# First full raw-Bass version of a fused transformer layer: layernorm, rotary causal attention with split-precision scores, and an fp8-rounded gated FFN, in two hand-synchronised phases

A Trainium2 kernel in raw Bass, reviewed for correctness before it was run.

## The reference

~~~python
import numpy as np
import jax
import jax.numpy as jnp
def _softmax(x, axis=-1):
    return jax.nn.softmax(x, axis=axis)
def _gelu(x):
    return jax.nn.gelu(x, approximate=True)
def _silu(x):
    return jax.nn.silu(x)
def _sigmoid(x):
    return jax.nn.sigmoid(x)
def _layernorm(x, axis=-1, eps=1e-05):
    m = jnp.mean(x, axis=axis, keepdims=True)
    v = jnp.var(x, axis=axis, keepdims=True)
    return (x - m) / jnp.sqrt(v + eps)
def _scatter_add(tgt, idx, src, axis=0):
    return tgt.at[idx].add(src)
def _segment_sum(src, seg, n):
    return jax.ops.segment_sum(src, seg, n)
kernel_name = 'mk_prb_d1_jaxref_r8_ec47f4'
def setup_inputs(seed: int=0):
    np.random.seed(seed)
    _w = jnp.asarray
    def _L0_attn_setup():
        import jax, jax.numpy as jnp
        import numpy as np
        import math
        N_HEADS = 16
        def _rope_cache(seq_len, head_dim, dtype):
            half = head_dim // 2
            inv_freq = 1.0 / 10000.0 ** (jnp.arange(half, dtype=jnp.float32) / half)
            t = jnp.arange(seq_len, dtype=jnp.float32)
            freqs = jnp.einsum('t,f->tf', t, inv_freq)
            cos = jnp.repeat(jnp.cos(freqs), 2, axis=-1).astype(dtype)
            sin = jnp.repeat(jnp.sin(freqs), 2, axis=-1).astype(dtype)
            return (cos, sin)
        def _rotate_half(x):
            x1 = x[..., ::2]
            x2 = x[..., 1::2]
            return jnp.stack((-x2, x1), axis=-1).reshape(x.shape)
        key = jax.random.key(seed)
        ks = jax.random.split(key, 5)
        B, T, D = (2, 256, 256)
        s = 1.0 / math.sqrt(D)
        return {'x': jax.random.normal(ks[0], (B, T, D), dtype=jnp.float32), 'Wq': jax.random.normal(ks[1], (D, D), dtype=jnp.float32) * s, 'Wk': jax.random.normal(ks[2], (D, D), dtype=jnp.float32) * s, 'Wv': jax.random.normal(ks[3], (D, D), dtype=jnp.float32) * s, 'Wo': jax.random.normal(ks[4], (D, D), dtype=jnp.float32) * s}
    _L0_attn_in = _L0_attn_setup()
    def _L0_ffn_setup():
        import jax, jax.numpy as jnp
        import numpy as np
        BF16 = jnp.bfloat16
        E4M3 = jnp.float8_e4m3fn
        FEATURES = 256
        HIDDEN = 1024
        B, S = (4, 256)
        def _qdot(x, w, out_dtype=BF16):
            return jnp.dot(x.astype(E4M3), w.astype(E4M3), preferred_element_type=out_dtype)
        key = jax.random.key(seed)
        k1, k2, k3 = jax.random.split(key, 3)
        x = jax.random.normal(k1, (B, S, FEATURES), dtype=BF16)
        w_gating = jax.random.normal(k2, (2, FEATURES, HIDDEN), dtype=jnp.float32) / np.sqrt(FEATURES)
        w_linear = jax.random.normal(k3, (HIDDEN, FEATURES), dtype=jnp.float32) / np.sqrt(HIDDEN)
        return {'x': x, 'w_gating': w_gating, 'w_linear': w_linear}
    _L0_ffn_in = _L0_ffn_setup()
    _d = {'L0_attn_x': _L0_attn_in['x'], 'L0_attn_Wq': _L0_attn_in['Wq'], 'L0_attn_Wk': _L0_attn_in['Wk'], 'L0_attn_Wv': _L0_attn_in['Wv'], 'L0_attn_Wo': _L0_attn_in['Wo'], 'L0_ffn_w_gating': _L0_ffn_in['w_gating'], 'L0_ffn_w_linear': _L0_ffn_in['w_linear']}
    _x0 = _d['L0_attn_x']
    _d['L0_attn_x'] = jax.random.normal(jax.random.fold_in(jax.random.key(seed), 1), (4, 512, 256), dtype=_x0.dtype)
    del _x0
    return _d
def reference(L0_attn_x, L0_attn_Wq, L0_attn_Wk, L0_attn_Wv, L0_attn_Wo, L0_ffn_w_gating, L0_ffn_w_linear):
    def _L0_attn_ref(x, Wq, Wk, Wv, Wo):
        import jax, jax.numpy as jnp
        import numpy as np
        import math
        N_HEADS = 16
        def _rope_cache(seq_len, head_dim, dtype):
            half = head_dim // 2
            inv_freq = 1.0 / 10000.0 ** (jnp.arange(half, dtype=jnp.float32) / half)
            t = jnp.arange(seq_len, dtype=jnp.float32)
            freqs = jnp.einsum('t,f->tf', t, inv_freq)
            cos = jnp.repeat(jnp.cos(freqs), 2, axis=-1).astype(dtype)
            sin = jnp.repeat(jnp.sin(freqs), 2, axis=-1).astype(dtype)
            return (cos, sin)
        def _rotate_half(x):
            x1 = x[..., ::2]
            x2 = x[..., 1::2]
            return jnp.stack((-x2, x1), axis=-1).reshape(x.shape)
        B, T, D = x.shape
        H = N_HEADS
        hd = D // H
        def proj(W):
            return (x @ W.T).reshape(B, T, H, hd).transpose(0, 2, 1, 3)
        q, k, v = (proj(Wq), proj(Wk), proj(Wv))
        cos, sin = _rope_cache(T, hd, x.dtype)
        q = q * cos + _rotate_half(q) * sin
        k = k * cos + _rotate_half(k) * sin
        att = jnp.einsum('bhqd,bhkd->bhqk', q, k) / math.sqrt(hd)
        mask = jnp.triu(jnp.full((T, T), -jnp.inf, dtype=att.dtype), k=1)
        att = jax.nn.softmax(att + mask, axis=-1)
        out = jnp.einsum('bhqk,bhkd->bhqd', att, v)
        out = out.transpose(0, 2, 1, 3).reshape(B, T, D)
        return out @ Wo.T
    def _L0_ffn_ref(x, w_gating, w_linear):
        import jax, jax.numpy as jnp
        import numpy as np
        BF16 = jnp.bfloat16
        E4M3 = jnp.float8_e4m3fn
        FEATURES = 256
        HIDDEN = 1024
        B, S = (4, 256)
        def _qdot(x, w, out_dtype=BF16):
            return jnp.dot(x.astype(E4M3), w.astype(E4M3), preferred_element_type=out_dtype)
        ff_gate = _qdot(x, w_gating[0])
        gate_value = jax.nn.gelu(ff_gate)
        ff1 = _qdot(x, w_gating[1])
        activations = gate_value * ff1
        outputs = _qdot(activations, w_linear)
        return outputs
    x = L0_attn_x
    xn = _layernorm(x, axis=-1)
    x = x + _L0_attn_ref(xn, L0_attn_Wq, L0_attn_Wk, L0_attn_Wv, L0_attn_Wo) + _L0_ffn_ref(xn, L0_ffn_w_gating, L0_ffn_w_linear)
    return x
_drawn_inputs = setup_inputs
def setup_inputs(seed=0):
    import zlib
    import numpy as np
    out = dict(_drawn_inputs(seed))
    spreads = {}
    factors = {}
    for name, (base, spread) in spreads.items():
        noise = np.random.default_rng([zlib.crc32(name.encode()), seed]).standard_normal(out[name].shape)
        drawn = base * np.exp(spread * noise) if base else spread * noise
        out[name] = jnp.asarray(drawn.astype(out[name].dtype))
    for name, factor in factors.items():
        out[name] = (out[name] * factor).astype(out[name].dtype)
    return out
~~~

## The kernel

A first version; none has passed the check yet.

The kernel computes x + attention(LN(x)) + FFN(LN(x)) for four batches in two phases, each engine running its own loop and ordered only by hand-written semaphores with initial credits. Phase A normalises, projects QKV, applies the rotary table, runs the FFN with e4m3 rounding of the gated product done by adding and subtracting a large power-of-two multiple, and spills high and low float32r parts of q and k to DRAM. Phase B loads those parts as 64-row stacks and computes causal scores once for the row maxima. It then recomputes them transposed with the negated maximum folded in as two extra contraction rows, so that exp, PV and the output projection follow directly. Scratch for preparation, phase A and phase B shares the same SBUF bytes.

~~~python
from contextlib import ExitStack
import numpy as np
import concourse.bass as bass
from concourse import mybir
ALU = mybir.AluOpType
ACT = mybir.ActivationFunctionType
AX = mybir.AxisListType
F32, F32R, BF16 = mybir.dt.float32, mybir.dt.float32r, mybir.dt.bfloat16
FP8, U16, U32 = mybir.dt.float8e4, mybir.dt.uint16, mybir.dt.uint32
P = 128
B, T, D = 4, 512, 256
H, HD = 16, 16
F = 1024
TT = T // P
C = D // P
FM = F // P
HG = 4
G = H // HG
MROW = 4 * HD
SCALE = HD ** -0.5
EPS = 1e-5
NEG = -1e30
ROUND = 1.5 * 2.0 ** 20
TINY = 2.0 ** -6
UNITS = [(3, h, 1) for h in range(4)] + [(2, h, 1) for h in range(4)] + [(1, 0, 2), (1, 2, 2), (0, 0, 4)]
NU = len(UNITS)
def width(tile):
    return P * (tile + 1)
def build(nc, x, wq, wk, wv, wo, w_gating, w_linear, rope, out):
    with ExitStack() as ctx:
        def sb(name, shape, dt=F32, at=ctx):
            return at.enter_context(nc.sbuf_tensor(name, shape, dt))
        def sem(name):
            return ctx.enter_context(nc.semaphore(name))
        q_scr = nc.dram_tensor("q_scr", [B, C, 8, 2, HD, T], F32, kind="Internal").ap()
        k_scr = nc.dram_tensor("k_scr", [B, C, 8, 3, HD, T], F32, kind="Internal").ap()
        m_scr = nc.dram_tensor("m_scr", [G, 2, HG, T], F32, kind="Internal").ap()
        res = sb("res", [P, B * TT, D])
        v_all = sb("v_all", [P, B * C, TT, P])
        attn = sb("attn", [P, C, TT, P])
        attn_t = sb("attn_t", [P, C, P])
        y_out = sb("y_out", [P, TT, D])
        w_qkv_t = sb("w_qkv_t", [P, C, 3 * D])
        w_o_t = sb("w_o_t", [P, C, D])
        w_gu8 = sb("w_gu8", [P, 2, C, F], BF16)
        w_dn8 = sb("w_dn8", [P, FM, D], BF16)
        ident = sb("ident", [P, P])
        ident_b = sb("ident_b", [P, P], BF16)
        mask_b = sb("mask_b", [P, P], BF16)
        rope_sb = sb("rope_sb", [P, TT, 32])
        zeros = sb("zeros", [2, HG * T])
        q_st = [sb(f"q_st{g}", [P, HG, T], F32R) for g in range(G)]
        k_st = [sb(f"k_st{g}", [P, HG, T], F32R) for g in range(G)]
        stats = sb("stats", [P, B * TT, 6])
        mean_var = sb("mean_var", [P, B * TT, 2])
        rstd = sb("rstd", [P, B * TT])
        half = sb("half", [P, B * TT])
        with ExitStack() as prep:
            w_raw = [sb(f"w_raw{n}", [P, C, D], at=prep) for n in range(4)]
            w_gu = sb("w_gu", [P, 2, C, F], at=prep)
            w_dn = sb("w_dn", [P, FM, D], at=prep)
            w_mag = [sb(f"w_mag{n}", [P, F], at=prep) for n in range(2)]
            w_big = [sb(f"w_big{n}", [P, F], at=prep) for n in range(2)]
        with ExitStack() as pa:
            hl = sb("hl", [P, 2, 4, T], F32R, at=pa)
            xn = sb("xn", [P, TT, D], at=pa)
            xn_t = sb("xn_t", [P, C, T], at=pa)
            xn_t8 = sb("xn_t8", [P, C, T], FP8, at=pa)
            rot1 = [sb(f"rot1_{n}", [P, 2 * D], at=pa) for n in range(2)]
            rot2 = [sb(f"rot2_{n}", [P, 2 * D], at=pa) for n in range(2)]
            qk = [sb(f"qk{n}", [P, 2 * D], at=pa) for n in range(2)]
            gate = [sb(f"gate{n}", [P, T], BF16, at=pa) for n in range(2)]
            prod = [sb(f"prod{n}", [P, T], BF16, at=pa) for n in range(2)]
            mag = [sb(f"mag{n}", [P, T], BF16, at=pa) for n in range(2)]
            big = [sb(f"big{n}", [P, T], BF16, at=pa) for n in range(2)]
            summed = [sb(f"summed{n}", [P, T], at=pa) for n in range(2)]
            act8 = sb("act8", [P, FM, T], BF16, at=pa)
        with ExitStack() as pb:
            probs = {t: sb(f"probs{t}", [P, HG, width(t)], at=pb) for t in range(TT)}
            v_st = [sb(f"v_st{n}", [P, TT, HG, 32], at=pb) for n in range(2)]
            pv_sb = sb("pv_sb", [P, T], at=pb)
            m_t = sb("m_t", [2 * HG, T], F32R, at=pb)
            m_neg = [sb(f"m_neg{n}", [P, TT, HG], at=pb) for n in range(2)]
            m_parts = [sb(f"m_parts{n}", [P, TT, 2, HG], F32R, at=pb) for n in range(2)]
            denom = [sb(f"denom{n}", [P, TT, HG], at=pb) for n in range(2)]
        def ps(name, shape):
            return ctx.enter_context(nc.psum_tensor(name, shape, F32))
        bank = [ps(f"bank{n}", [P, 512])[:] for n in range(3)]
        pair = ps("pair", [P, 2, 512])
        bank += [pair[:, 0, :], pair[:, 1, :]]
        bank += [ps(f"bank{n}", [P, 512])[:] for n in range(5, 8)]
        s_x, s_w = sem("x_loaded"), [sem(f"w_loaded{n}") for n in range(4)]
        s_gu, s_dn, s_rope = sem("w_gu_loaded"), sem("w_dn_loaded"), sem("rope_loaded")
        s_const = sem("consts_made")
        s_cpool = sem("pool_const_step")
        s_wt, s_wtc = sem("w_turned"), sem("w_turned_copied")
        s_wstep, s_wbig, s_w8 = sem("w_round_step"), sem("w_round_summed"), sem("w_rounded")
        s_zero = sem("fixed_rows_set")
        s_stat0, s_stat, s_rstd, s_lnp = sem("ln_sums"), sem("ln_stats"), sem("rstd_ready"), sem("ln_pool_step")
        s_xn, s_xt, s_xte, s_x8 = sem("xn_ready"), sem("xn_turned"), sem("xn_t_ready"), sem("xn_t8_ready")
        s_qkv, s_rot, s_ve = sem("qkv_done"), sem("rotary_products"), sem("v_copied")
        s_qk, s_qkt, s_hi, s_lo = sem("qk_ready"), sem("qk_turned"), sem("hi_ready"), sem("lo_ready")
        s_ga, s_up, s_gel, s_prod = sem("gate_done"), sem("up_done"), sem("gelu_done"), sem("product_done")
        s_pst, s_sum, s_a8 = sem("product_step"), sem("round_summed"), sem("act8_ready")
        s_down, s_res = sem("down_done"), sem("res_done")
        s_scr = sem("parts_stored")
        s_stk = [sem(f"stack_loaded{g}") for g in range(G)]
        s_ml = [sem(f"max_loaded{g}") for g in range(G)]
        s_mst = sem("max_stored")
        s_s1, s_s1r = sem("s1_done"), sem("s1_reduced")
        s_mh, s_m = sem("max_hi_ready"), sem("max_parts_ready")
        s_mt, s_mte = sem("max_turned"), sem("max_turned_copied")
        s_s2, s_exp, s_sel = sem("s2_done"), sem("exp_done"), sem("probs_masked")
        s_vz, s_vs = sem("v_stack_set"), sem("v_stack_ready")
        s_pv, s_pve = sem("pv_done"), sem("pv_copied")
        s_ot, s_den, s_norm = sem("pv_turned"), sem("denominator_ready"), sem("attn_ready")
        s_at, s_ate, s_y, s_ye, s_out = (sem("attn_turned"), sem("attn_t_ready"), sem("wo_done"),
                                         sem("y_ready"), sem("out_stored"))
        def w_chunk(n):
            return w_gu[:, n // 2, n % 2, :] if n < 4 else w_dn[:, 4 * (n - 4):4 * (n - 3), :].rearrange(
                "p m d -> p (m d)")
        def w8_chunk(n):
            return w_gu8[:, n // 2, n % 2, :] if n < 4 else w_dn8[:, 4 * (n - 4):4 * (n - 3), :].rearrange(
                "p m d -> p (m d)")
        out_t = out.rearrange("b (t p) d -> b p t d", p=P)
        def store_y(sp, i):
            sp.wait_ge(s_ye, TT * i + TT)
            sp.dma_start(out_t[bass.ds(i, 1)].rearrange("b p t d -> (b p) t d"), y_out[:]).then_inc(s_out, 16)
        block = ctx.enter_context(nc.Block())
        @block.sync
        def _(sp):
            for s, credit in ((s_xt, TT), (s_qkt, 2), (s_down, TT), (s_prod, 2), (s_a8, 2), (s_qk, 2),
                              (s_res, 2), (s_scr, 160), (s_s1r, 3), (s_exp, 3), (s_pv, 1), (s_norm, 1),
                              (s_out, 16)):
                sp.sem_inc(s, credit)
            xr = x.rearrange("b (t p) d -> p (b t) d", p=P)
            for b in range(B):
                sp.dma_start(res[:, b * TT:(b + 1) * TT, :], xr[:, b * TT:(b + 1) * TT, :]).then_inc(s_x, 16)
                sp.wait_ge(s_x, 16 * (b + 1))
            sp.dma_start(w_gu[:], w_gating.rearrange("g (c p) f -> p g c f", p=P)).then_inc(s_gu, 16)
            sp.dma_start(w_dn[:], w_linear.rearrange("(m p) d -> p m d", p=P)).then_inc(s_dn, 16)
            with sp.Fori(0, B) as i:
                sp.wait_ge(s_hi, TT * i + TT)
                sp.wait_ge(s_lo, TT * i + TT)
                for c in range(C):
                    for n in range(2):
                        sp.dma_start(q_scr[bass.ds(i, 1), c, :, n],
                                     hl[:, n, c, :].bitcast(F32)).then_inc(s_scr, 16)
                    for n in range(3):
                        sp.dma_start(k_scr[bass.ds(i, 1), c, :, n],
                                     hl[:, n % 2, C + c, :].bitcast(F32)).then_inc(s_scr, 16)
                sp.wait_ge(s_scr, 160 * i + 320)
            def load_stacks(i, g):
                c, h0 = g // 2, HG * (g % 2)
                b = bass.ds(i, 1)
                src_q = q_scr[b, c, h0:h0 + HG].rearrange("b h a d t -> (b a d) h t")
                src_k = k_scr[b, c, h0:h0 + HG].rearrange("b h a d t -> (b a d) h t")
                for n in range(2):
                    sp.dma_start(q_st[g][32 * n:32 * n + 32].bitcast(F32), src_q).then_inc(s_stk[g], 16)
                    sp.dma_start(k_st[g][32 * n:32 * n + 32].bitcast(F32),
                                 src_k[HD * n:HD * n + 32]).then_inc(s_stk[g], 16)
                sp.dma_start(q_st[g][MROW:MROW + 2].bitcast(F32),
                             zeros[:].rearrange("r (h t) -> r h t", h=HG)).then_inc(s_stk[g], 16)
            def store_max(n, g):
                sp.wait_ge(s_mte, n + 1)
                sp.dma_start(m_scr[g].rearrange("a h t -> (a h) t"), m_t[:].bitcast(F32)).then_inc(s_mst, 16)
                sp.wait_ge(s_mst, 16 * n + 16)
                sp.dma_start(q_st[g][MROW:MROW + 2].bitcast(F32), m_scr[g]).then_inc(s_ml[g], 16)
            sp.wait_ge(s_zero, 2)
            for g in range(3):
                load_stacks(0, g)
            store_max(0, 0)
            def step(i, g, last=False):
                n = G * i + g
                if not (last and g > 0):
                    sp.wait_ge(s_s2, NU * n + 1)
                    load_stacks(i + (g + 3) // G, (g + 3) % G)
                if not (last and g == G - 1):
                    store_max(n + 1, (g + 1) % G)
            with sp.Fori(0, B - 1) as i:
                for g in range(G):
                    step(i, g)
                store_y(sp, i)
            for g in range(G):
                step(B - 1, g, last=True)
            store_y(sp, B - 1)
            sp.wait_ge(s_out, 16 * B + 16)
        @block.gpsimd
        def _(pool):
            pool.memset(ident[:], 0.0).then_inc(s_cpool, 1)
            pool.memset(mask_b[:], 0.0).then_inc(s_cpool, 1)
            pool.wait_ge(s_cpool, 2)
            pool.affine_select(ident[:], ident[:], [[-1, P]], ALU.not_equal, 1.0,
                               base=0, channel_multiplier=1).then_inc(s_cpool, 1)
            pool.affine_select(mask_b[:], mask_b[:], [[-1, P]], ALU.is_ge, NEG,
                               base=0, channel_multiplier=1).then_inc(s_const, 1)
            pool.wait_ge(s_cpool, 3)
            pool.tensor_copy(ident_b[:], ident[:]).then_inc(s_const, 1)
            for g in range(G):
                pool.memset(q_st[g][MROW:P].bitcast(F32), 0.0)
                last = pool.memset(k_st[g][MROW:P].bitcast(F32), 0.0)
            last.then_inc(s_cpool, 1)
            pool.memset(zeros[:], 0.0).then_inc(s_zero, 1)
            pool.wait_ge(s_cpool, 4)
            for g in range(G):
                last = pool.memset(k_st[g][MROW:MROW + 2].bitcast(F32), 1.0)
            last.then_inc(s_zero, 1)
            pool.memset(half[:], -0.5).then_inc(s_lnp, 1)
            pool.wait_ge(s_stat, B * TT)
            pool.tensor_scalar(rstd[:], mean_var[:, :, 1], EPS, None, ALU.add).then_inc(s_lnp, 1)
            pool.wait_ge(s_lnp, 2)
            pool.tensor_tensor(rstd[:], rstd[:], half[:], ALU.pow).then_inc(s_rstd, 1)
            for n in range(6):
                pool.wait_ge(s_wbig, n + 1)
                pool.tensor_tensor(w8_chunk(n), w_chunk(n), w_big[n % 2][:], ALU.subtract).then_inc(s_w8, 1)
            with pool.Fori(0, B) as i:
                for k in range(TT):
                    pool.wait_ge(s_rot, TT * i + k + 1)
                    pool.wait_ge(s_qkt, TT * i + k + 1)
                    pool.tensor_tensor(qk[k % 2][:], rot1[k % 2][:], rot2[k % 2][:],
                                       ALU.add).then_inc(s_qk, 1)
                    for m in (2 * k, 2 * k + 1):
                        pool.wait_ge(s_sum, FM * i + m + 1)
                        pool.wait_ge(s_down, TT * i + TT)
                        pool.tensor_tensor(act8[:, m, :], summed[m % 2][:], big[m % 2][:],
                                           ALU.subtract).then_inc(s_a8, 1)
            pool.wait_ge(s_scr, 160 * B + 160)
            for n in range(2):
                pool.memset(v_st[n][:], 0.0).then_inc(s_vz, 1)
            pool.wait_ge(s_vz, 2)
            for n in range(2):
                pool.memset(v_st[n][:, :, :, HD:HD + 1], 1.0).then_inc(s_vz, 1)
            def load_v(i, g):
                src = v_all[:, bass.ds(C * i + g // 2, 1), :, 64 * (g % 2):64 * (g % 2) + 64]
                pool.tensor_copy(v_st[g % 2][:, :, :, 0:HD],
                                 src.rearrange("p o t (h d) -> p (o t) h d", h=HG)).then_inc(s_vs, 1)
            def select(n, tile, upto):
                pool.wait_ge(s_exp, NU * n + upto + 3)
                diag = probs[tile][:, :, 0:P]
                pool.affine_select(diag, diag, [[0, HG], [1, P]], ALU.is_ge, 0.0,
                                   base=0, channel_multiplier=-1).then_inc(s_sel, 1)
            pool.wait_ge(s_vz, 4)
            load_v(0, 0)
            def step(i, g, last=False):
                n = G * i + g
                if not (last and g == G - 1):
                    pool.wait_ge(s_pv, n + 1)
                    load_v(i + (g + 1) // G, (g + 1) % G)
                for tile, upto in ((3, 4), (2, 8), (1, 10), (0, 11)):
                    select(n, tile, upto)
            with pool.Fori(0, B - 1) as i:
                for g in range(G):
                    step(i, g)
            for g in range(G):
                step(B - 1, g, last=True)
        @block.scalar
        def _(act):
            for n, w in enumerate((wq, wk, wv, wo)):
                act.dma_start(w_raw[n][:], w.rearrange("(c p) i -> p c i", p=P)).then_inc(s_w[n], 16)
            act.dma_start(rope_sb[:], rope).then_inc(s_rope, 16)
            for n in range(4):
                act.wait_ge(s_wt, n + 1)
                dst = w_qkv_t[:, :, n * D:(n + 1) * D] if n < 3 else w_o_t[:]
                act.copy(dst, bank[n].rearrange("p (c o) -> p c o", c=C)).then_inc(s_wtc, 1)
            with act.Fori(0, B) as i:
                act.wait_ge(s_xt, TT * i + 2 * TT)
                act.copy(xn_t[:], pair[:]).then_inc(s_xte, 1)
                def gelu(m):
                    act.wait_ge(s_ga, FM * i + m + 1)
                    act.wait_ge(s_prod, FM * i + m + 1)
                    src = bank[3] if m % 2 == 0 else bank[5]
                    act.activation(gate[m % 2][:], src[:], ACT.Gelu_apprx_tanh).then_inc(s_gel, 1)
                def hi(k):
                    act.wait_ge(s_qkt, TT * i + k + 3)
                    act.wait_ge(s_scr, 160 * i + 160)
                    act.copy(hl[:, 0, :, k * P:(k + 1) * P],
                             bank[2].rearrange("p (c t) -> p c t", c=4)).then_inc(s_hi, 1)
                for k in range(TT):
                    act.wait_ge(s_qkv, TT * i + k + 1)
                    act.copy(v_all[:, bass.ds(C * i, C), k, :],
                             bank[1][:, 0:D].rearrange("p (c f) -> p c f", c=C)).then_inc(s_ve, 1)
                    gelu(2 * k)
                    if k:
                        hi(k - 1)
                    gelu(2 * k + 1)
                hi(TT - 1)
            def turned_max(n):
                act.wait_ge(s_mt, n + 1)
                if not isinstance(n, int) or n > 0:
                    act.wait_ge(s_mst, 16 * n)
                act.copy(m_t[:], bank[7][0:2 * HG, :]).then_inc(s_mte, 1)
            turned_max(0)
            def step(i, g, last=False):
                n = G * i + g
                if not (last and g == G - 1):
                    turned_max(n + 1)
                for u, (tile, h, nh) in enumerate(UNITS):
                    act.wait_ge(s_s2, NU * n + u + 1)
                    w = width(tile)
                    act.activation(probs[tile][:, h:h + nh, :],
                                   bank[3 + u % 3][:, 0:nh * w].rearrange("p (h q) -> p h q", h=nh),
                                   ACT.Exp, scale=SCALE).then_inc(s_exp, 1)
                act.wait_ge(s_pv, n + 2)
                act.copy(pv_sb[:], bank[6][:]).then_inc(s_pve, 1)
            def turned_attn(i):
                for k in range(TT):
                    act.wait_ge(s_at, TT * i + k + 1)
                    act.copy(attn_t[:], bank[6][:, 0:D].rearrange("p (c t) -> p c t", c=C)).then_inc(s_ate, 1)
            with act.Fori(0, B - 1) as i:
                for g in range(G):
                    step(i, g)
                turned_attn(i)
            for g in range(G):
                step(B - 1, g, last=True)
            turned_attn(B - 1)
        @block.vector
        def _(dve):
            for t in range(B * TT):
                if t % TT == 0:
                    dve.wait_ge(s_x, 16 * (t // TT + 1))
                dve.bn_stats(stats[:, t, :], res[:, t, :]).then_inc(s_stat0, 1)
            for t in range(B * TT):
                if t == 0:
                    dve.wait_ge(s_stat0, B * TT)
                dve.bn_aggr(mean_var[:, t, :], stats[:, t, :]).then_inc(s_stat, 1)
            for n in range(6):
                dve.wait_ge(s_gu if n < 4 else s_dn, 16)
                if n >= 2:
                    dve.wait_ge(s_w8, n - 1)
                dve.tensor_scalar(w_mag[n % 2][:].bitcast(U32), w_chunk(n).bitcast(U32), 0x7F800000, None,
                                  ALU.bitwise_and).then_inc(s_wstep, 1)
                dve.wait_ge(s_wstep, 2 * n + 1)
                dve.tensor_scalar(w_big[n % 2][:], w_mag[n % 2][:], TINY, ROUND,
                                  ALU.max, ALU.mult).then_inc(s_wstep, 1)
                dve.wait_ge(s_wstep, 2 * n + 2)
                dve.tensor_tensor(w_chunk(n), w_chunk(n), w_big[n % 2][:], ALU.add).then_inc(s_wbig, 1)
            dve.wait_ge(s_rope, 16)
            dve.wait_ge(s_rstd, 1)
            dve.wait_ge(s_w8, 6)
            dve.wait_ge(s_wt, 4)
            def rope_part(k, lo, n, step=1):
                return rope_sb[:, k, lo:lo + n].unsqueeze(1).broadcast_to([P, 2 * H, n])
            with dve.Fori(0, B) as i:
                for k in range(TT):
                    dve.wait_ge(s_xt, TT * i + k + 1)
                    t = bass.ds(TT * i + k, 1)
                    dve.tensor_scalar(xn[:, k:k + 1, :], res[:, t, :], mean_var[:, t, 0], rstd[:, t],
                                      ALU.subtract, ALU.mult).then_inc(s_xn, 1)
                dve.wait_ge(s_xte, i + 1)
                dve.tensor_copy(xn_t8[:], xn_t[:], saturate=False).then_inc(s_x8, 1)
                def rotary(k):
                    dve.wait_ge(s_qkv, TT * i + k + 1)
                    dve.wait_ge(s_qk, TT * i + k + 1)
                    src = bank[0].rearrange("p (h d) -> p h d", h=2 * H)
                    pairs = bank[0].rearrange("p (h e o) -> p h e o", h=2 * H, o=2)
                    r2 = rot2[k % 2][:].rearrange("p (h e o) -> p h e o", h=2 * H, o=2)
                    dve.tensor_tensor(rot1[k % 2][:].rearrange("p (h d) -> p h d", h=2 * H), src,
                                      rope_part(k, 0, HD), ALU.mult)
                    dve.tensor_tensor(r2[:, :, :, 0], pairs[:, :, :, 1], rope_part(k, 16, 8), ALU.mult)
                    dve.tensor_tensor(r2[:, :, :, 1], pairs[:, :, :, 0], rope_part(k, 24, 8),
                                      ALU.mult).then_inc(s_rot, 1)
                def product(m):
                    o = m % 2
                    src = bank[4] if o == 0 else bank[6]
                    dve.wait_ge(s_up, FM * i + m + 1)
                    dve.wait_ge(s_gel, FM * i + m + 1)
                    dve.tensor_tensor(prod[o][:], src[:], gate[o][:], ALU.mult).then_inc(s_prod, 1)
                    dve.wait_ge(s_prod, FM * i + m + 3)
                    dve.tensor_scalar(mag[o][:].bitcast(U16), prod[o][:].bitcast(U16), 0x7F80, None,
                                      ALU.bitwise_and).then_inc(s_pst, 1)
                    dve.wait_ge(s_pst, 2 * (FM * i + m) + 1)
                    dve.wait_ge(s_a8, FM * i + m + 1)
                    dve.tensor_scalar(big[o][:], mag[o][:], TINY, ROUND, ALU.max, ALU.mult).then_inc(s_pst, 1)
                    dve.wait_ge(s_pst, 2 * (FM * i + m) + 2)
                    dve.tensor_tensor(summed[o][:], prod[o][:], big[o][:], ALU.add).then_inc(s_sum, 1)
                def lo(k):
                    dve.wait_ge(s_hi, TT * i + k + 1)
                    dve.tensor_tensor(hl[:, 1, :, k * P:(k + 1) * P],
                                      bank[2].rearrange("p (c t) -> p c t", c=4),
                                      hl[:, 0, :, k * P:(k + 1) * P].bitcast(F32),
                                      ALU.subtract).then_inc(s_lo, 1)
                for k in range(TT):
                    rotary(k)
                    product(2 * k)
                    if k:
                        lo(k - 1)
                    product(2 * k + 1)
                lo(TT - 1)
                for k in range(TT):
                    dve.wait_ge(s_down, TT * i + k + 5)
                    t = bass.ds(TT * i + k, 1)
                    src = bank[7] if k % 2 == 0 else bank[1]
                    dve.tensor_tensor(res[:, t, :], src[:, 0:D].unsqueeze(1), res[:, t, :],
                                      ALU.add).then_inc(s_res, 1)
            def reduce_max(n, g):
                for u, (tile, h, nh) in enumerate(UNITS):
                    w = width(tile)
                    dve.wait_ge(s_s1, NU * n + u + 1)
                    dve.tensor_reduce(m_neg[g % 2][:, tile, h:h + nh],
                                      bank[u % 3][:, 0:nh * w].rearrange("p (h k) -> p h k", h=nh),
                                      AX.X, ALU.max, negate=True).then_inc(s_s1r, 1)
                dve.wait_ge(s_s1r, NU * n + NU + 3)
                if not isinstance(n, int) or n >= 2:
                    dve.wait_ge(s_mt, n - 1)
                parts = m_parts[g % 2]
                dve.tensor_copy(parts[:, :, 0, :], m_neg[g % 2][:]).then_inc(s_mh, 1)
                dve.wait_ge(s_mh, n + 1)
                dve.tensor_tensor(parts[:, :, 1, :], m_neg[g % 2][:], parts[:, :, 0, :].bitcast(F32),
                                  ALU.subtract).then_inc(s_m, 1)
            def normalise(n, g):
                dve.wait_ge(s_ot, n + 1)
                src = bank[7].rearrange("p (t h e) -> p t h e", t=TT, h=HG)
                dve.reciprocal(denom[g % 2][:], src[:, :, :, HD]).then_inc(s_den, 1)
                dve.wait_ge(s_den, n + 1)
                c, o = g // 2, 64 * (g % 2)
                dve.tensor_tensor(attn[:, c, :, o:o + 64].rearrange("p t (h d) -> p t h d", h=HG),
                                  src[:, :, :, 0:HD],
                                  denom[g % 2][:].unsqueeze(3).broadcast_to([P, TT, HG, HD]),
                                  ALU.mult).then_inc(s_norm, 1)
            def add_res(i):
                for k in range(TT):
                    dve.wait_ge(s_y, TT * i + k + 1)
                    if k == 0:
                        dve.wait_ge(s_out, 16 * i + 16)
                    dve.tensor_tensor(y_out[:, k:k + 1, :], bank[3 + k % 2][:, 0:D].unsqueeze(1),
                                      res[:, bass.ds(TT * i + k, 1), :], ALU.add).then_inc(s_ye, 1)
            reduce_max(0, 0)
            reduce_max(1, 1)
            with dve.Fori(0, B - 1) as i:
                for g in range(G):
                    reduce_max(G * i + g + 2, g + 2)
                    normalise(G * i + g, g)
                add_res(i)
            for g in range(G):
                if g < 2:
                    reduce_max(G * (B - 1) + g + 2, g + 2)
                normalise(G * (B - 1) + g, g)
            add_res(B - 1)
        @block.tensor
        def _(pe):
            pe.wait_ge(s_cpool, 3)
            pe.wait_ge(s_const, 2)
            for n in range(4):
                pe.wait_ge(s_w[n], 16)
                for c in range(C):
                    for o in range(C):
                        last = pe.transpose(bank[n][:, c * D + o * P:c * D + (o + 1) * P],
                                            w_raw[n][:, o, c * P:(c + 1) * P], ident[:])
                last.then_inc(s_wt, 1)
            pe.wait_ge(s_wtc, 4)
            pe.wait_ge(s_w8, 6)
            with pe.Fori(0, B) as i:
                pe.wait_ge(s_prod, FM * i + 2)
                for k in range(TT):
                    pe.wait_ge(s_xn, TT * i + k + 1)
                    for c in range(C):
                        last = pe.transpose(pair[:, c, k * P:(k + 1) * P], xn[:, k, c * P:(c + 1) * P], ident[:])
                    last.then_inc(s_xt, 1)
                def qkv(k):
                    if k == 0:
                        pe.wait_ge(s_xte, i + 1)
                    pe.wait_ge(s_rot, TT * i + k) if k else pe.wait_ge(s_res, TT * i + 2)
                    if k:
                        pe.wait_ge(s_ve, TT * i + k)
                    for c in range(C):
                        pe.matmul(bank[0][:], xn_t[:, c, k * P:(k + 1) * P], w_qkv_t[:, c, 0:2 * D],
                                  start=(c == 0), stop=(c == C - 1))
                        last = pe.matmul(bank[1][:, 0:D], xn_t[:, c, k * P:(k + 1) * P],
                                         w_qkv_t[:, c, 2 * D:3 * D], start=(c == 0), stop=(c == C - 1))
                    last.then_inc(s_qkv, 1)
                def gate_up(m):
                    if m == 0:
                        pe.wait_ge(s_x8, i + 1)
                    pe.wait_ge(s_prod, FM * i + m + 1)
                    for w, (b, s) in enumerate((((3, 5)[m % 2], s_ga), ((4, 6)[m % 2], s_up))):
                        for c in range(C):
                            last = pe.matmul(bank[b][:], w_gu8[:, w, c, m * P:(m + 1) * P], xn_t8[:, c, :],
                                             start=(c == 0), stop=(c == C - 1))
                        last.then_inc(s, 1)
                def turn_qk(k):
                    pe.wait_ge(s_qk, TT * i + k + 3)
                    if k:
                        pe.wait_ge(s_lo, TT * i + k)
                    for c in range(4):
                        last = pe.transpose(bank[2][:, c * P:(c + 1) * P], qk[k % 2][:, c * P:(c + 1) * P],
                                            ident[:])
                    last.then_inc(s_qkt, 1)
                for k in range(TT):
                    qkv(k)
                    gate_up(2 * k)
                    if k:
                        turn_qk(k - 1)
                    gate_up(2 * k + 1)
                turn_qk(TT - 1)
                pe.wait_ge(s_a8, FM * i + FM + 2)
                pe.wait_ge(s_ve, TT * i + TT)
                for k in range(TT):
                    pe.wait_ge(s_res, TT * i + k + 1)
                    dst = bank[7] if k % 2 == 0 else bank[1]
                    for m in range(FM):
                        last = pe.matmul(dst[:, 0:D], act8[:, m, k * P:(k + 1) * P], w_dn8[:, m, :],
                                         start=(m == 0), stop=(m == FM - 1))
                    last.then_inc(s_down, 1)
            def s1(n, g, units):
                for u in units:
                    tile, h, nh = UNITS[u]
                    w = width(tile)
                    pe.wait_ge(s_s1r, NU * n + u + (2 if u < 2 else 1))
                    b = bank[u % 3]
                    for hh in range(nh):
                        pe.matmul(b[:, hh * w:(hh + 1) * w],
                                  q_st[g][:, h + hh, tile * P:(tile + 1) * P], k_st[g][:, h + hh, 0:w],
                                  start=(hh == 0), stop=False, skip_group_check=True)
                    diag = b[:, 0:nh * w].rearrange("p (h k) -> p h k", h=nh)[:, :, w - P:w]
                    pe.matmul(diag, ident_b[:], mask_b[:].unsqueeze(1).broadcast_to([P, nh, P]),
                              start=False, stop=True, skip_group_check=True).then_inc(s_s1, 1)
            def turn_max(n, g):
                pe.wait_ge(s_m, n + 1)
                if not isinstance(n, int) or n > 0:
                    pe.wait_ge(s_mte, n)
                    pe.wait_ge(s_norm, n)
                for t in range(TT):
                    last = pe.transpose(bank[7][0:2 * HG, t * P:(t + 1) * P],
                                        m_parts[g % 2][:, t].bitcast(F32).rearrange("p a h -> p (a h)"), ident[:])
                last.then_inc(s_mt, 1)
            def s2(n, g, u):
                tile, h, nh = UNITS[u]
                w, j = width(tile), TT - 1 - tile
                b = bank[3 + u % 3]
                pe.wait_ge(s_exp, NU * n + u + (2 if u < 2 else 1))
                for hh in range(nh):
                    last = pe.matmul(b[:, hh * w:(hh + 1) * w], k_st[g][:, h + hh, j * P:(j + 1) * P],
                                     q_st[g][:, h + hh, j * P:T], start=True, stop=True)
                last.then_inc(s_s2, 1)
            def pv(n, g, tile):
                j = TT - 1 - tile
                pe.wait_ge(s_sel, TT * n + j + 1)
                if j == 0:
                    pe.wait_ge(s_vs, n + 1)
                for h in range(HG):
                    last = pe.matmul(bank[6][32 * h:32 * h + 32, j * P:T], v_st[g % 2][:, j, h, :],
                                     probs[tile][:, h, :], start=(j == 0), stop=(j == TT - 1))
                if j == TT - 1:
                    last.then_inc(s_pv, 1)
            def turn_pv(n):
                pe.wait_ge(s_pve, n + 1)
                for t in range(TT):
                    last = pe.transpose(bank[7][:, t * P:(t + 1) * P], pv_sb[:, t * P:(t + 1) * P], ident[:])
                last.then_inc(s_ot, 1)
            def step(i, g, last=False):
                n = G * i + g
                more = not (last and g >= 2)
                g2 = (g + 2) % G
                if not (last and g == G - 1):
                    turn_max(n + 1, g + 1)
                if more:
                    pe.wait_ge(s_stk[g2], 80 * (i + (g + 2) // G) + 80)
                pe.wait_ge(s_ml[g], 16 * i + 16)
                for u in range(NU):
                    s2(n, g, u)
                    if more and u < 7:
                        s1(n + 2, g2, [u])
                pv(n, g, 3)
                if more:
                    s1(n + 2, g2, [7])
                for tile in (2, 1, 0):
                    pv(n, g, tile)
                if more:
                    s1(n + 2, g2, [8, 9, 10])
                if not (last and g == G - 1):
                    pe.wait_ge(s_mte, n + 2)
                else:
                    pe.wait_ge(s_norm, n + 1)
                turn_pv(n)
            def project(i):
                for k in range(TT):
                    pe.wait_ge(s_norm, G * i + G + 1)
                    if k:
                        pe.wait_ge(s_ate, TT * i + k)
                    for c in range(C):
                        last = pe.transpose(bank[6][:, c * P:(c + 1) * P], attn[:, c, k, :], ident[:])
                    last.then_inc(s_at, 1)
                    pe.wait_ge(s_ate, TT * i + k + 1)
                    if k >= 2:
                        pe.wait_ge(s_ye, TT * i + k - 1)
                    for c in range(C):
                        last = pe.matmul(bank[3 + k % 2][:, 0:D], attn_t[:, c, :], w_o_t[:, c, :],
                                         start=(c == 0), stop=(c == C - 1))
                    last.then_inc(s_y, 1)
                pe.wait_ge(s_ye, TT * i + TT)
            for n in range(2):
                pe.wait_ge(s_stk[n], 80)
                s1(n, n, range(NU))
            turn_max(0, 0)
            with pe.Fori(0, B - 1) as i:
                for g in range(G):
                    step(i, g)
                project(i)
            for g in range(G):
                step(B - 1, g, last=True)
            project(B - 1)
def rotary_table():
    half = HD // 2
    inv_freq = np.float32(1.0) / np.float32(10000.0) ** (np.arange(half, dtype=np.float32) / np.float32(half))
    angle = np.arange(T, dtype=np.float32)[:, None] * inv_freq.astype(np.float32)[None, :]
    cos, sin = np.cos(angle), np.sin(angle)
    table = np.concatenate([np.repeat(cos, 2, axis=1), -sin, sin], axis=1).astype(np.float32)
    return np.ascontiguousarray(table.reshape(TT, P, 32).transpose(1, 0, 2))
_INS = ["L0_attn_x", "L0_attn_Wq", "L0_attn_Wk", "L0_attn_Wv", "L0_attn_Wo", "L0_ffn_w_gating", "L0_ffn_w_linear"]
def kernel(**inputs):
    import concourse.bacc as bacc
    from concourse.bass_utils import run_bass_kernel_spmd
    nc = bacc.Bacc("TRN2", target_bir_lowering=False, num_devices=1)
    arrays, args = {}, []
    for name in _INS:
        arrays[name] = np.ascontiguousarray(inputs[name])
    arrays["rotary_table"] = rotary_table()
    for name, a in arrays.items():
        args.append(nc.dram_tensor(name, a.shape, mybir.dt.from_np(a.dtype), kind="ExternalInput").ap())
    args.append(nc.dram_tensor("out", (B, T, D), F32, kind="ExternalOutput").ap())
    build(nc, *args)
    return run_bass_kernel_spmd(nc, [arrays], core_ids=[0]).results[0]["out"]
~~~

## The check

The check is the build for the chip, then a run in the instruction-level simulator with its race detector on. The run must end, and the outputs must be finite and agree with the reference within bounds. The ways it can end:

A. it passes
B. a data race: two accesses to the same memory (SBUF, PSUM or DRAM) that nothing orders, a PSUM bank conflict among them
C. a semaphore race: a wait that different increments can meet, or an increment or clear that is not ordered with a wait and can change what the wait sees
D. deadlock or hang: instructions wait on each other for ever, whether the build finds the cycle, the simulator stops, or the run times out
E. NaN or inf turns up in an output or on the way
F. wrong values: finite, but they differ from the reference by more than the check allows
G. a read of memory that was never written or still holds another tile's data, or an access out of bounds
H. the build refuses the kernel: no space, an operand or instruction that the hardware rules do not allow, or a check of the builder such as low-precision accumulation
I. the chip stops the program with an error

## The review, before the run

**Space.** Persistent tensors take about 135 KiB per partition and the phase A set 57 KiB. The total is about 192 KiB, under the roughly 208 KiB the Trainium skill's SBUF page calls usable. PSUM uses exactly eight banks.

**SBUF reuse.**
- Preparation to phase A is closed by `dve.wait_ge(s_w8, 6)` and `dve.wait_ge(s_wt, 4)`.
- `probs` lies over `hl` and `xn`. It is reached only through `s_scr`, the stack loads and `s_s2`.
- `v_st` lies over `xn_t`. Pool waits for `s_scr` at 800 first.
- `m_t` and `m_neg` lie over `rot1`. PE has already waited for `s_qk` at 18, so every pool add is done.

**Phase A counts.**
- `s_prod` (credit 2) gives `gate_up(m)` product m-2. `s_a8` protects `summed` and `big`, `s_qk` protects `rot1` and `rot2`, and `s_qkt` protects `qk`.
- `s_scr` rises by 160 a trip from a credit of 160, matching the waits in `hi` and SP.
- Bank 1 is shared by V and the odd down-projection tiles. Inside the loop `qkv(0)` waits for `s_res` at `TT * i + 2`. With credit 2 that means all earlier residual adds.

**Phase A to phase B.** This place deserves the least trust.
- The last trip's down matmul k=3 writes bank 1. DVE reads it in `dve.tensor_tensor(res[:, t, :], src[:, 0:D].unsqueeze(1), ...)`.
- PE's last `s_res` wait is `TT * i + k + 1` = 16. With credit 2 this proves 14 adds, so k=2 (bank 7) and k=3 (bank 1) stay open.
- PE next waits for `s_stk[0]` at 80 and enters `s1(0, 0, range(NU))`. Unit 1 takes `bank[u % 3]` = bank 1 and writes 512 columns.
- Unit 1's wait is `NU * n + u + 2` = 3, and the SP credit of 3 meets it alone.
- `s_stk` does not help. Of phase A's signals SP waited only for `s_hi`, `s_lo` and `s_scr`, and `lo(TT - 1)` precedes the residual adds on DVE.
- The DVE read of bank 1 columns 0 to 255 and the PE write of the same columns therefore have no ordering path. The spill and reload probably make the read finish first in time, but no semaphore says so. No wait on `s_res` ever reaches 18.
- The neighbours are safe. Bank 0 is ordered by `s_rot` to `s_qk`, bank 2 by `s_lo` through the DMA, and bank 7 by `s_m`, which follows the adds on DVE. Banks 3 to 6 are ordered by `s_a8`.

**Phase B steady state.**
- `s_s1r` and `s_exp` (credit 3, offsets 2 or 1, 11 units over 3 banks) release each bank after its last reader, including the wrap from units 9 and 10 to units 0 and 1.
- Bank 7 alternates `turn_max(n+1)` and `turn_pv(n)` under `s_norm` and `s_mte`. Bank 6 is closed by `s_pve` and `s_ate`. `project` ends on `s_ye`.
- A stack is reloaded only after the first `s2` of the next group. Zero rows, then max rows, are ordered through `s_stk`, the reduction and `s_mte`.
- Tracing SP, PE, ACT, DVE and Pool through a step shows no cycle. Each credit is consumed before the other producer's first increment.

**Layouts and numerics.**
- The stack order (hi, lo, hi, lo) against (hi, lo, lo, hi) gives all four products.
- Both causal masks have the right direction, and the ones column supplies the denominator.
- `ROUND` at 1.5·2^20 times the exponent gives three mantissa bits and the right subnormal step.
- Rows 66 to 127 of the stacks are zeroed. Bank 6 is fully written before its copy.

**Builder risks.** The `q_scr` and `k_scr` stores pair a [1, 8, 16, 512] destination with a [128, 512] source. The gate matmul mixes bf16 with fp8. The float32r stacks are filled through fp32 bitcasts. `pv` closes its group on a column subset without `skip_group_check`. None of these is plainly illegal from the code.

Chances: A 14%, B 57%, C 4%, D 3%, E 1%, F 5%, G 2%, H 12%, I 2%.

Forecast: B.

## The result

The version failed with a data race.

~~~text
RaceCondition: Serialization hazard (Pool instruction with Q7 core 4 writing SBUF partitions 64-79 then Pool instruction with Q7 core 0 writing SBUF partitions 64-79): the earlier instruction is Pool instruction #10 and engine Pool is only synchronized with Pool instructions through #8 when the current instruction issues; two Q7 cores both reading, or both writing, the same 16 SBUF partitions at the same time can corrupt data and hang the Pool engine (seen on trn2 hardware). Make the Pool engine wait for the earlier instruction's completion before it issues the current one.
Earlier instruction:
I-347 :  PL TensorCopy wait:S[pool_const_step]>=3 out=[dt.bfloat16@ident_b_set:[[128, 128], [1, 128]]] in=[dt.float32@ident_set:[[128, 128], [1, 128]]]  update:S[consts_made]++1
Current instruction:
I-348 :  PL Memset out=[dt.float32@q_st0_set+131072:[[2048, 64], [1, 2048]]] mode=Const constant=0 
~~~

## The repair

A later version passed the same check. Against the failing version:

~~~diff
--- before.py
+++ after.py
@@ -65,7 +65,8 @@
             hl = sb("hl", [P, 2, 4, T], F32R, at=pa)
             xn = sb("xn", [P, TT, D], at=pa)
             xn_t = sb("xn_t", [P, C, T], at=pa)
-            xn_t8 = sb("xn_t8", [P, C, T], FP8, at=pa)
+            xn_8 = sb("xn_8", [P, C, T], FP8, at=pa)
+            xn_t8 = sb("xn_t8", [P, C, T], BF16, at=pa)
             rot1 = [sb(f"rot1_{n}", [P, 2 * D], at=pa) for n in range(2)]
             rot2 = [sb(f"rot2_{n}", [P, 2 * D], at=pa) for n in range(2)]
             qk = [sb(f"qk{n}", [P, 2 * D], at=pa) for n in range(2)]
@@ -125,7 +126,11 @@
         out_t = out.rearrange("b (t p) d -> b p t d", p=P)
         def store_y(sp, i):
             sp.wait_ge(s_ye, TT * i + TT)
+            hold(sp)
             sp.dma_start(out_t[bass.ds(i, 1)].rearrange("b p t d -> (b p) t d"), y_out[:]).then_inc(s_out, 16)
+        s_held = sem("held")
+        def hold(engine):
+            engine.sem_inc(s_held, 1)
         block = ctx.enter_context(nc.Block())
         @block.sync
         def _(sp):
@@ -142,6 +147,7 @@
             with sp.Fori(0, B) as i:
                 sp.wait_ge(s_hi, TT * i + TT)
                 sp.wait_ge(s_lo, TT * i + TT)
+                hold(sp)
                 for c in range(C):
                     for n in range(2):
                         sp.dma_start(q_scr[bass.ds(i, 1), c, :, n],
@@ -150,7 +156,9 @@
                         sp.dma_start(k_scr[bass.ds(i, 1), c, :, n],
                                      hl[:, n % 2, C + c, :].bitcast(F32)).then_inc(s_scr, 16)
                 sp.wait_ge(s_scr, 160 * i + 320)
+                hold(sp)
             def load_stacks(i, g):
+                hold(sp)
                 c, h0 = g // 2, HG * (g % 2)
                 b = bass.ds(i, 1)
                 src_q = q_scr[b, c, h0:h0 + HG].rearrange("b h a d t -> (b a d) h t")
@@ -196,15 +204,12 @@
                                base=0, channel_multiplier=1).then_inc(s_const, 1)
             pool.wait_ge(s_cpool, 3)
             pool.tensor_copy(ident_b[:], ident[:]).then_inc(s_const, 1)
+            pool.wait_ge(s_const, 2)
             for g in range(G):
                 pool.memset(q_st[g][MROW:P].bitcast(F32), 0.0)
                 last = pool.memset(k_st[g][MROW:P].bitcast(F32), 0.0)
             last.then_inc(s_cpool, 1)
-            pool.memset(zeros[:], 0.0).then_inc(s_zero, 1)
             pool.wait_ge(s_cpool, 4)
-            for g in range(G):
-                last = pool.memset(k_st[g][MROW:MROW + 2].bitcast(F32), 1.0)
-            last.then_inc(s_zero, 1)
             pool.memset(half[:], -0.5).then_inc(s_lnp, 1)
             pool.wait_ge(s_stat, B * TT)
             pool.tensor_scalar(rstd[:], mean_var[:, :, 1], EPS, None, ALU.add).then_inc(s_lnp, 1)
@@ -236,6 +241,7 @@
                                  src.rearrange("p o t (h d) -> p (o t) h d", h=HG)).then_inc(s_vs, 1)
             def select(n, tile, upto):
                 pool.wait_ge(s_exp, NU * n + upto + 3)
+                hold(pool)
                 diag = probs[tile][:, :, 0:P]
                 pool.affine_select(diag, diag, [[0, HG], [1, P]], ALU.is_ge, 0.0,
                                    base=0, channel_multiplier=-1).then_inc(s_sel, 1)
@@ -315,6 +321,7 @@
             turned_attn(B - 1)
         @block.vector
         def _(dve):
+            dve.memset(zeros[:], 0.0).then_inc(s_zero, 1)
             for t in range(B * TT):
                 if t % TT == 0:
                     dve.wait_ge(s_x, 16 * (t // TT + 1))
@@ -334,6 +341,10 @@
                                   ALU.max, ALU.mult).then_inc(s_wstep, 1)
                 dve.wait_ge(s_wstep, 2 * n + 2)
                 dve.tensor_tensor(w_chunk(n), w_chunk(n), w_big[n % 2][:], ALU.add).then_inc(s_wbig, 1)
+            dve.wait_ge(s_cpool, 4)
+            for g in range(G):
+                last = dve.memset(k_st[g][MROW:MROW + 2].bitcast(F32), 1.0)
+            last.then_inc(s_zero, 1)
             dve.wait_ge(s_rope, 16)
             dve.wait_ge(s_rstd, 1)
             dve.wait_ge(s_w8, 6)
@@ -347,7 +358,11 @@
                     dve.tensor_scalar(xn[:, k:k + 1, :], res[:, t, :], mean_var[:, t, 0], rstd[:, t],
                                       ALU.subtract, ALU.mult).then_inc(s_xn, 1)
                 dve.wait_ge(s_xte, i + 1)
-                dve.tensor_copy(xn_t8[:], xn_t[:], saturate=False).then_inc(s_x8, 1)
+                hold(dve)
+                dve.tensor_copy(xn_8[:], xn_t[:], saturate=False).then_inc(s_x8, 1)
+                dve.wait_ge(s_x8, 2 * i + 1)
+                hold(dve)
+                dve.tensor_copy(xn_t8[:], xn_8[:]).then_inc(s_x8, 1)
                 def rotary(k):
                     dve.wait_ge(s_qkv, TT * i + k + 1)
                     dve.wait_ge(s_qk, TT * i + k + 1)
@@ -470,7 +485,7 @@
                     last.then_inc(s_qkv, 1)
                 def gate_up(m):
                     if m == 0:
-                        pe.wait_ge(s_x8, i + 1)
+                        pe.wait_ge(s_x8, 2 * i + 2)
                     pe.wait_ge(s_prod, FM * i + m + 1)
                     for w, (b, s) in enumerate((((3, 5)[m % 2], s_ga), ((4, 6)[m % 2], s_up))):
                         for c in range(C):
@@ -588,6 +603,10 @@
                                          start=(c == 0), stop=(c == C - 1))
                     last.then_inc(s_y, 1)
                 pe.wait_ge(s_ye, TT * i + TT)
+            pe.wait_ge(s_res, TT * B + 2)
+            pe.wait_ge(s_lo, TT * B)
+            pe.wait_ge(s_rot, TT * B)
+            pe.wait_ge(s_prod, FM * B + 2)
             for n in range(2):
                 pe.wait_ge(s_stk[n], 80)
                 s1(n, n, range(NU))
~~~

## Which parts matter

Each of these was run through the same check:

- the repair without its part at lines 145 to 154 (from `for c in range(C):`) of the failing version: passed the check
- only the part of the repair at lines 199 to 207 (from `for g in range(G):`) of the failing version: deadlocked ("DeadlockException: Deadlock detected! / simulate(): machine quiescent with 19 timeline(s) still parked — deadlock: /   core 0 I-144: parked on SemWait { wait: SyncWait { sync_type: semaphore, id: 115, ant_name: Some("fixed_rows_set"), wait_mode: sem_ge_imm, wait_value: Some(2), wait_reg: None }, receive_overhead_ns: 0 }")
- the repair without its part at lines 239 to 318 (from `diag = probs[tile][:, :, 0:P]`) of the failing version: deadlocked ("DeadlockException: Deadlock detected! / simulate(): machine quiescent with 19 timeline(s) still parked — deadlock: /   core 0 I-146: parked on SemWait { wait: SyncWait { sync_type: semaphore, id: 115, ant_name: Some("fixed_rows_set"), wait_mode: sem_ge_imm, wait_value: Some(2), wait_reg: None }, receive_overhead_ns: 0 }")
- the repair without its part at lines 337 to 350 (from `dve.wait_ge(s_rope, 16)`) of the failing version: deadlocked ("DeadlockException: Deadlock detected! / simulate(): machine quiescent with 5 timeline(s) still parked — deadlock: /   core 0 I-1338: parked on SemWait { wait: SyncWait { sync_type: semaphore, id: 132, ant_name: Some("up_done"), wait_mode: sem_ge_reg, wait_value: None, wait_reg: Some("DVE_tmp_1335") }, receive_overhead_ns: 11 }")
- the repair without its part at lines 473 to 591 (from `pe.wait_ge(s_x8, i + 1)`) of the failing version: failed with a data race ("RaceCondition: Single-core race (core 0) / WRITE(xn_t8) without proper synchronization with prior op READ(xn_t8) which is PE instruction #35, but this WRITE is only synchronized with PE instructions through #24. / Prior Instruction I-2031 :  PE Matmult out=[dt.float32@bank6_set:[[512, 128], [1, 512]]] in=[dt.bfloat16@xn_t8_set:[[1024, 128], [1, 512]], dt.bfloat16@w_gu8_set+2176:[[4096, 128], [1, 128]]] start_tensor_calc=True stop_tensor_calc=False tile_size=(128, 128) tile_position=(0, 0) ")
- only the part of the repair at lines 68 to 129 (from `xn_t8 = sb("xn_t8", [P, C, T], FP8, at=pa)`) of the failing version: failed with a data race, as before

## Why

**The fault.** In the reported pair, from Pool's opening sequence, Pool does not wait for an instruction before a differently placed one issues:

- `pool.tensor_copy(ident_b[:], ident[:]).then_inc(s_const, 1)` writes 128 partitions.
- `pool.memset(q_st[g][MROW:P].bitcast(F32), 0.0)` comes next and writes 64 partitions starting at 64.

By the message, core 4 writes partitions 64-79 for the copy and core 0 writes them for the memset. The core therefore appears to be counted from the instruction's start partition. The tensors are different, so no byte is shared. The hazard is two cores writing one 16-partition group with nothing between them.

**The numbers.** Pool's last wait before the memset is `pool.wait_ge(s_cpool, 3)`. Its three increments come from the two opening memsets and the `affine_select` on `ident`. That fits "synchronized with Pool instructions through #8": the `affine_select` on `mask_b` would be #9 and the copy is #10. Both signal only `s_const`, for which Pool never waits. The message names `q_st0`, so this is the memset at `g` = 0.

**The cure.** `pool.wait_ge(s_const, 2)` needs both `s_const` increments, so #9 and #10 have completed before the memset issues. This orders the instructions; it does not merely quiet the check. The reported memset is unchanged, and only this line was added in front of it. The run with only lines 199 to 207 no longer reported the hazard.

**The move to DVE.** In the failing code, `pool.memset(k_st[g][MROW:MROW + 2].bitcast(F32), 1.0)` also starts at partition 64. The 128-partition `pool.memset(half[:], -0.5)` follows it with no wait for it. By the same rule that pair carries the same hazard. The repair puts the ones on DVE and keeps `pool.wait_ge(s_cpool, 4)` ahead of `half`. Adding only the `s_const` wait was not run. The `zeros` memset starts at partition 0, so by the same counting core 0 meets only core 0 there. No run isolates its move.

**The deadlocks** come from splitting coupled edits.

- SP's `sp.wait_ge(s_zero, 2)` stands after its store loop and before the first `load_stacks`. Lines 199 to 207 delete both Pool increments. Alone, they leave `s_zero` at 0 and SP waits for ever.
- Without lines 239 to 318, DVE's `zeros` memset is missing, so at most one increment arrives and SP waits at the same place.
- Without lines 337 to 350, DVE makes one `s_x8` increment per trip, then in `product(0)` waits for `s_up`. PE comes to `gate_up(0)` and waits for `s_x8` at 2 before the matmuls that raise `s_up`. Only 1 can arrive on the first trip, so each waits for the other.

Without lines 473 to 591, PE waits for `i + 1`. The first of the two copies meets that on the first trip, so PE can read `xn_t8` before or while the second copy writes it. This race belongs to the new two-copy form, not to the reported fault.

**Unrelated or unsettled.** The edits at lines 68 to 129 alone left the race as before. The three `hold(sp)` calls at lines 145 to 154 are not needed for the check, and nothing waits on `s_held`. The other `hold` calls were not tested on their own.

It is not settled whether the fp8 moving operand against bf16 weights would have failed. Nor is it settled whether `pe.wait_ge(s_res, TT * B + 2)` and the three waits after it were needed. The run without them failed earlier, on `xn_t8`.

## On a chip

By the tool message, it can go wrong there too: two Q7 cores writing the same 16 partitions at once "can corrupt data and hang the Pool engine (seen on trn2 hardware)". Of this hazard, the Trainium skill's GPSIMD reference confirms only that consecutive Pool instructions are no barrier between cores. Its fixed core-to-partition map would not itself predict this pair, and this kernel was not shown on a chip.

## The review in hindsight

The letter was right, but the cause named was not the one reported. The review put its weight on bank 1 between the phases: "No wait on `s_res` ever reaches 18." The repair adds exactly that wait, and the reading holds up: a credit of 2 and a last wait of 16 prove only 14 adds. No run reached that point without the wait, so it is neither confirmed nor refuted as a reported race.

The reported place was passed over in "Rows 66 to 127 of the stacks are zeroed." That checks the contents of the rows, not what orders the instruction that sets them. The review does not discuss what orders Pool's setup instructions among themselves, although Pool was used there with changing partition starts.

The code shows the gap. After `pool.wait_ge(s_cpool, 3)`, the copy of `ident_b` over 128 partitions is followed at once by a memset on `q_st[g][MROW:P]`. The copy's only signal, `s_const`, is waited for by PE and never by Pool. The skill's warning about consecutive Pool instructions could have prompted a list of Pool pairs with no wait between them, although that warning concerns reads of what another core wrote and the skill's fixed core map would not have singled this pair out.

Of the builder risks it listed, the scratch stores, the bitcast fills and the `pv` group close kept their form in the passing version, though the fill with ones moved to DVE. The fp8 operand was changed.

## What to carry to other kernels

Check which semaphore the earlier instruction increments and whether Pool itself waits on it; a signal that another engine waits on does not by itself order Pool. When setup work moves between engines, carry its increments along in the same change, or a distant wait can no longer be met.
